# A change to a kernel

A Trainium2 kernel in raw Bass. Each change is traced through the code before it is run; then its result is given, and at the end why.

## The inputs

From the reference program:

~~~python
kernel_name = 'mk_gnn_ffn_d2_gnn_r16_4bb171'
~~~

The reference program's inputs, by name, type and shape:

~~~text
x: float32 [6250, 256]
src: int32 [100000]
dst: int32 [100000]
edge_attr_4: float32 [100000, 4]
edge_weight: float32 [100000]
L0_gnn_W1: float32 [256, 512]
L0_gnn_b1: float32 [512]
L0_gnn_W2: float32 [512, 256]
L0_gnn_b2: float32 [256]
L0_ffn_router_w: float32 [8, 256]
L0_ffn_w1: float32 [8, 256, 256]
L0_ffn_b1: float32 [8, 256]
L0_ffn_w2: float32 [8, 256, 256]
L0_ffn_b2: float32 [8, 256]
L1_gnn_mlp_w: float32 [5, 512, 256]
L1_gnn_mlp_b: float32 [5, 256]
L1_gnn_ew1: float32 [5, 1, 128]
L1_gnn_ew2: float32 [5, 3, 128]
L1_gnn_bn_g: float32 [5, 256]
L1_gnn_bn_b: float32 [5, 256]
L1_ffn_W_gat: float32 [256, 16]
L1_ffn_att_src: float32 [4, 4]
L1_ffn_att_dst: float32 [4, 4]
L1_ffn_b_gat: float32 [16]
L1_ffn_ln_gamma: float32 [16]
L1_ffn_ln_beta: float32 [16]
L1_ffn_W1: float32 [4, 256, 512]
L1_ffn_b1: float32 [4, 512]
L1_ffn_W2: float32 [4, 512, 256]
L1_ffn_b2: float32 [4, 256]
L1_ffn_edge_index: int32 [2, 65536]
~~~

## The kernel

This version passes the check below. Parts that the changes do not touch are left out, as marked.

~~~python
from contextlib import ExitStack
import concourse.bass as bass
from concourse import mybir
F32 = mybir.dt.float32
I32 = mybir.dt.int32
BF16 = mybir.dt.bfloat16
F16 = mybir.dt.float16
F32R = mybir.dt.float32r
ALU = mybir.AluOpType
ACT = mybir.ActivationFunctionType
AX = mybir.AxisListType
ds = bass.ds
P = 128
N, D = 6250, 256
NT = -(-N // P)
NP = NT * P
FB = D // P
# ... lines 18 to 24 left out
GT = 7
NG = NT // GT
GW = GT * P
# ... lines 28 to 34 left out
HEADS, XD = 4, 4
HX = HEADS * XD
XB = 8
LN_EPS = 1e-5
BN_EPS = 1e-5
BIG = 1e30
START = 1
TW = D + 4
AW = HEADS + HX
TRI = 3 * HEADS
GAW = AW + TRI // 2
# ... lines 46 to 53 left out
RA, RC, RD = 3, 6, 2
# ... lines 55 to 63 left out
NQ = LQ + HQ
LP = -(-(LQ + NT - 1) // SU) * SU
HP = -(-(-(-HEAVY // P) + HK - 1) // SU) * SU
NPR = LP + HP
assert NQ % SU == 0 and LP == LQ + NT - 1 and HEAVY <= HW_N * E1 // NT and NPR <= 1024 and HP < 512
PAIR_ROW, PAIR_SLOT, PAIR_LAND, PAIR_FREE = 32, NPR, 2 * NPR, 2 * NPR + NPR // U
# ... lines 70 to 83 left out
    def __init__(self, eng, sem, base=0):
        self.eng, self.sem, self.n = eng, sem, base
    def __call__(self, ins, wait=True):
# ... lines 87 to 90 left out
def hold(eng):
    eng.nop(nofuse=True)
class Shared:
    pass
class Space:
    def __init__(self, nc, ctx, sems, name):
        self.nc, self.ctx, self.sems, self.name = nc, ctx, sems, name
    def sb(self, name, shape, dt=F32):
        return self.ctx.enter_context(self.nc.sbuf_tensor(f"{self.name}_{name}", shape, dt))[:]
    def ps(self, name, shape):
        return self.ctx.enter_context(self.nc.psum_tensor(f"{self.name}_{name}", shape, F32))[:]
    def sem(self, name, dma=False, pool_dma=False):
        handle = self.nc.alloc_semaphore(f"{self.name}_{name}")
        if not pool_dma:
            self.sems.append(handle)
        if not (dma or pool_dma):
            self.nc.sync.sem_inc(handle, START)
        return handle
class Sort:
    def __init__(self, sp, sh, T, nchunks, key, rec, row, cw, one, cuts=(), keys=NT, win=None,
                 by_dve=None):
        parts, self.one, self.keys, self.by_dve = P, one, keys, keys if by_dve is None else by_dve
        self.sh, self.parts, self.T, self.nchunks = sh, parts, T, nchunks
        self.cuts = [0, *cuts, T]
        self.key, self.rec, self.row, self.cw, self.counts = key, rec, row, cw, None
# ... lines 116 to 125 left out
        self.after = sp.sb("after", [lanes, nchunks])
# ... lines 127 to 133 left out
        self.link, self.summed, self.turned = sp.sem("link"), sp.sem("summed"), sp.sem("turned")
# ... lines 135 to 140 left out
    def dve(self, nc, dve):
        self.dve_keys(nc, dve)
        self.dve_places(nc, dve)
    def dve_keys(self, nc, dve):
        link = Chain(dve, self.link)
# ... lines 146 to 171 left out
        sh, parts, before, keys = self.sh, self.parts, self.begun_at, self.by_dve
# ... lines 173 to 180 left out
        link, keys = Chain(dve, self.link, before + keys), self.keys
# ... lines 182 to 206 left out
        sh = self.sh
# ... lines 208 to 217 left out
        sh, parts, n_t, before = self.sh, self.parts, t1 - t0, link.n
# ... lines 219 to 245 left out
        link = Chain(dve, self.link, before + keys * per)
# ... lines 247 to 257 left out
    def pe(self, nc, pe):
        sh, parts = self.sh, self.parts
        pe.wait_ge(self.counted, START + 1)
        nc.tensor.matmul(self.earlier, sh.below[0:parts, :], self.count, start=True, stop=True)
        nc.tensor.matmul(self.all, sh.ones[0:parts, :], self.count, start=True, stop=True).then_inc(self.summed, 1)
        self._tables_pe(nc, pe)
    def _tables_pe(self, nc, pe):
        sh = self.sh
# ... lines 266 to 278 left out
        self.by, self.srcs = sp.sb("by", [P, T]), srcs
# ... lines 280 to 285 left out
        self.marks, self.cum, self.low = sp.sb("marks", [P, 3, keys]), sp.sb("cum", [P, keys]), sp.sb("low", [P, keys])
# ... lines 287 to 294 left out
        self.total, self.before = sp.sb("total", [P, 1]), self.sums[:, self.spare + 8:self.spare + 9]
# ... lines 296 to 302 left out
        sh, row = self.sh, slice(PAIR_ROW, PAIR_ROW + 1)
# ... lines 304 to 341 left out
        sh, keys, row = self.sh, self.keys, slice(PAIR_ROW, PAIR_ROW + 1)
        ends = self.ends[:, 1:keys + 1]
        last, cut, begin = (self.marks[:, n, :] for n in range(3))
# ... lines 345 to 407 left out
        nc.tensor.matmul(self.before, self.sh.below, self.total, start=True, stop=True).then_inc(self.ranked, 1)
    def _tables_pe(self, nc, pe):
        sh = self.sh
# ... lines 411 to 426 left out
        for n, (k0, k1, _, _, c0, c1) in enumerate(self.PARTS):
# ... lines 428 to 430 left out
    def __init__(self, sp, T, row, rec, table, last_lanes=P):
        self.T, self.row, self.rec, self.table, self.last_lanes = T, row, rec, table, last_lanes
        self.written = [sp.sem(f"written{h}", pool_dma=True) for h in range(RINGS)]
# ... lines 434 to 459 left out
    def __init__(self, sp, nchunks, nodes, table, width, place=True):
        self.table, self.width = table, width
        self.turns = nchunks // SU
        self.nodes = nodes
        self.rows = [sp.sb(f"rows{s}", [P, U, width]) for s in range(S)] if place else None
        self.here = [sp.sem(f"here{s}", pool_dma=True) for s in range(S)]
        self.used = sp.sem("used")
# ... lines 467 to 477 left out
    def __init__(self, sp, sh, g, edges, cw, agg, agge=None, place=True, by=None):
        self.by = by
        self.sh, self.g, self.edges, self.cw, self.agg, self.agge = sh, g, edges, cw, agg, agge
# ... lines 481 to 484 left out
        self.added = [sp.sem(f"added{u}") for u in range(U)]
# ... lines 486 to 547 left out
        rows = sort_tables[PAIR_ROW:PAIR_ROW + 1, :].bitcast(I32)
# ... lines 549 to 555 left out
        self.raw = sp.sb("raw", [P, SU, RC])
        self.raw_here = [sp.sem(f"raw_here{s}", dma=True) for s in range(S)]
        self.landed, self.copied, self.attr_made = sp.sem("landed"), sp.sem("copied"), sp.sem("attr_made")
# ... lines 559 to 590 left out
        it = pairs_before(l) // SU + i
# ... lines 592 to 660 left out
        self.sh, self.table = sh, table
        self.windows, self.end = tables[:, PAIR_KEY:PAIR_KEY + HP], tables[:, PAIR_END:PAIR_END + HK]
        self.source, self.cell = take(P, HP), take(P, HP)
# ... lines 664 to 666 left out
        self.kept = [take(P, GCODES // 2).bitcast(F16) for _ in range(2)]
# ... lines 668 to 671 left out
        self.stored = [sp.sem(f"stored{j}", dma=True) for j in range(2)]
# ... lines 673 to 732 left out
class Dense:
# ... lines 734 to 738 left out
    LOADS = GROUPS * QUARTERS
# ... lines 740 to 746 left out
        self.sh, self.table, self.blocks, self.bank = sh, table, blocks, banks
# ... lines 748 to 758 left out
        self.here = [sp.sem(f"dense_here{j}", dma=True) for j in range(self.SLOTS)]
        self.cut, self.split = sp.sem("dense_cut"), sp.sem("dense_split")
# ... lines 761 to 853 left out
def group_rows(table, g):
    return table[ds(g * GW, GW), :].rearrange("(t p) d -> p t d", p=P)
# ... lines 856 to 859 left out
        self.sh, self.tok, self.x0, self.both, self.x2 = sh, sh.agg, x0, both, x2
        self.first, self.router, self.mixture = first, router, mixture
        self.w1, self.w2 = sp.sb("w1", [P, XB, FB, self.HB2 * P]), sp.sb("w2", [P, XB * self.HB2, D])
        self.b1, self.b2 = sp.sb("b1", [P, XB * self.HB2]), sp.sb("b2", [P, XB, D])
        weights = sp.sb("weights", [P, FB * self.HB1 * P + self.HB1 * D])
# ... lines 865 to 871 left out
        self.xn = spare(P, GT, D)
        self.c1, self.c2 = spare(P, self.HB1), spare(P, D)
        self.head = spare(P, FB, XB)
        self.logits, self.share = spare(P, NT, XB), spare(P, NT, XB)
        self.stats, self.mv = [spare(P, GT, 6) for _ in range(2)], [spare(P, GT, 2) for _ in range(2)]
        self.rstd = [spare(P, GT) for _ in range(2)]
        self.pre = [sp.ps(f"pre{j}", [P, 512])[:, 0:HW] for j in range(self.PRES)]
        banks = [sp.ps(f"y{j}", [P, 512]) for j in range(self.SLOTS2)]
        self.y, self.prod = [bank[:, 0:D] for bank in banks], banks[self.SLOTS2 - 1]
        self.turn = sp.ps("turn", [P, 512])[:, 0:D]
        self.first_here, self.head_here = sp.sem("first_here", dma=True), sp.sem("head_here", dma=True)
# ... lines 883 to 892 left out
        self.both_done, self.head_done, self.logit_kept = sp.sem("both_done"), sp.sem("head_done"), sp.sem("logit_kept")
        self.stated, self.aggred = sp.sem("stated"), sp.sem("aggred")
        self.var_done, self.root_done, self.inverted = sp.sem("var_done"), sp.sem("root_done"), sp.sem("inverted")
        self.xn_done, self.turned, self.kept = sp.sem("xn_done"), sp.sem("turned"), sp.sem("kept")
        self.link = sp.sem("link")
# ... lines 898 to 901 left out
        w1, b1, w2, b2 = self.first
# ... lines 903 to 912 left out
        w1, b1, w2, b2 = self.mixture
# ... lines 914 to 928 left out
        def load(g):
            sp.dma_start(self.acc2[g % 3], group_rows(self.both, g)).then_inc(self.base_here[g % 3], 16)
# ... lines 931 to 944 left out
        sh = self.sh
# ... lines 946 to 1121 left out
        stats, mv, rstd = self.stats[k % 2], self.mv[k % 2], self.rstd[k % 2]
# ... lines 1123 to 1132 left out
        mv, rstd = self.mv[k % 2], self.rstd[k % 2]
# ... lines 1134 to 1207 left out
class LastFfn:
    def __init__(self, sp, sh, tok, HB, w1, b1, w2, b2, share, base, out, parts, take):
        self.tok, self.HB, self.d, self.share, self.base, self.out = tok, HB, (w1, b1, w2, b2), share, base, out
# ... lines 1211 to 1213 left out
        self.w1, self.w2 = sp.sb("w1", [P, FB, HB * P]), sp.sb("w2", [P, HB, D])
        self.b1, self.b2 = sp.sb("b1", [P, HB]), sp.sb("b2", [P, D])
# ... lines 1216 to 1218 left out
        self.loaded = sp.sem("loaded", dma=True)
        self.here, self.stored = ([sp.sem(f"{n}{j}", dma=True) for j in range(2)] for n in ("here", "stored"))
# ... lines 1221 to 1254 left out
    def pe(self, nc, pe):
        HB = self.HB
# ... lines 1257 to 1294 left out
    def dve(self, nc, dve):
        terms = len(self.parts) + 1
        dve.wait_ge(self.loaded, 4 * 16)
        for g in range(NG):
            acc = self.acc[g % 2]
            dve.wait_ge(self.here[g % 2], (g // 2 + 1) * 16 * terms)
            for n in range(terms):
                for s in range(GT):
# ... lines 1303 to 1305 left out
                    if n + 1 < terms:
                        of, weight = self.old[n][g % 2][:, s, :], self.parts[n][1][:, t, :]
                    else:
                        of, weight = self.b2, self.share[:, t, :]
# ... lines 1310 to 1316 left out
class Norm:
    def __init__(self, sp, sh, src, normed=None, both=None, tok=None, head=None, head_out=None, add=None,
                 summed=None, depth=2):
# ... lines 1320 to 1350 left out
    def sp(self, nc, sp):
        def load(g, j):
            sp.dma_start(self.x[j % self.depth], group_rows(self.src, g)).then_inc(self.here[j % self.depth], 16)
# ... lines 1354 to 1424 left out
    def pe(self, nc, pe):
        if self.add is None and self.tok is None:
            return
        for g in range(0, NG):
# ... lines 1429 to 1437 left out
            def head(t):
# ... lines 1439 to 1445 left out
            for t in range(GT):
                j = t % 2
                pe.wait_ge(self.xn_done, START + g * GT + t + 1)
                pe.wait_ge(self.copied[j], START + g * (4 - j) + t // 2)
# ... lines 1450 to 1452 left out
                ins.then_inc(self.turned, 1)
# ... lines 1454 to 1457 left out
    def act(self, nc, act):
        for g in range(0, NG):
            if self.add is not None:
                act.wait_ge(self.add_turned, START + g * GT)
                for f in range(FB):
                    ins = nc.scalar.activation(self.raw[:, f, :], self.add[:, f, ds(g * GW, GW)], ACT.Identity,
                                               bias=self.sh.shift[:, f:f + 1], scale=self.sh.scale[:, f:f + 1])
                ins.then_inc(self.applied, 1)
            act.wait_ge(self.var_done, START + g + 1)
            nc.scalar.activation(self.rstd, self.rstd, ACT.Sqrt).then_inc(self.root_done, 1)
            for t in range(GT if self.tok is not None else 0):
                j = t % 2
                act.wait_ge(self.turned, START + g * GT + t + 1)
                if self.head is not None:
                    act.wait_ge(self.head_done, START + g * GT)
# ... lines 1473 to 1478 stand in the diff
    def __init__(self, sp, sh, win, rec, out):
        self.sh, self.win, self.rec, self.place, self.out = sh, win, rec, rec[:, :, 1], out
        bf = mybir.dt.bfloat16
# ... lines 1482 to 1484 left out
        self.low, self.dinv = sp.sb("low", [NT, P]), sp.sb("dinv", [NT, P])
        bank = sp.ps("bank", [P, 512])
        self.deg, self.col = bank[0:NT, 0:P], bank[:, P:P + NT]
        self.squared, self.made, self.counted = sp.sem("squared"), sp.sem("made"), sp.sem("counted")
        self.floored, self.some_done, self.root_done = sp.sem("floored"), sp.sem("some_done"), sp.sem("root_done")
        self.inverted = sp.sem("inverted")
        self.dinv_done, self.turned = sp.sem("dinv_done"), sp.sem("turned")
        self.stored = sp.sem("stored", dma=True)
    def columns(self, i):
        return min(self.COLS, E1T - i * self.COLS)
    def dve_end(self, nc, dve):
# ... lines 1496 to 1498 left out
        nc.vector.tensor_scalar(self.low, self.deg, 1.0, None, ALU.min).then_inc(self.floored, 1)
        nc.vector.tensor_scalar(self.dinv, self.deg, 1.0, None, ALU.max).then_inc(self.some_done, 1)
        dve.wait_ge(self.root_done, START + 1)
        nc.vector.reciprocal(self.dinv, self.dinv).then_inc(self.inverted, 1)
        dve.wait_ge(self.floored, START + 1)
        dve.wait_ge(self.inverted, START + 1)
        nc.vector.tensor_tensor(self.dinv, self.dinv, self.low, ALU.mult).then_inc(self.dinv_done, 1)
# ... lines 1506 to 1530 left out
    def act(self, nc, act):
        for i in range(self.STEPS):
            self.act_step(nc, act, i)
        act.wait_ge(self.some_done, START + 1)
        nc.scalar.activation(self.dinv, self.dinv, ACT.Sqrt).then_inc(self.root_done, 1)
    def sp(self, nc, sp):
        sp.wait_ge(self.dinv_done, START + 1)
        sp.dma_start(self.out, self.dinv).then_inc(self.stored, 16)
        sp.wait_ge(self.stored, 16)
class LayerWeights:
    def __init__(self, sp, mlp_w, mlp_b, ew1, ew2, bn_g, bn_b):
# ... lines 1542 to 1550 left out
    def dve(self, nc, dve):
        nc.vector.memset(self.ewt, 0.0).then_inc(self.ew_clear, 1)
# ... lines 1553 to 1565 left out
class Layers:
# ... lines 1567 to 1571 left out
    def __init__(self, sp, sh, scat, edges, pairs, table, blocks, given):
# ... lines 1573 to 1624 left out
    def act(self, nc, act):
# ... lines 1626 to 1635 left out
        def normalise(l):
            act.wait_ge(self.bn_ready, START + l)
            for m in range(self.TILES):
                for f in range(FB):
                    here = sh.h[:, f, m * HW:(m + 1) * HW]
                    ins = nc.scalar.activation(here, here, ACT.Relu, bias=sh.shift[:, f:f + 1],
                                               scale=sh.scale[:, f:f + 1])
# ... lines 1643 to 1746 left out
    def dve(self, nc, dve):
# ... lines 1748 to 1793 left out
        def spread(l, m, n):
            dve.wait_ge(self.relu_done, START + l * self.TILES + m + 1)
            for o in range(FB):
                ins = nc.vector.bn_stats(self.stats[:, o, m, :], sh.h[:, o, m * HW:m * HW + n])
            return ins
# ... lines 1799 to 1834 left out
class Shares:
    def __init__(self, sp, v, E, all_first, share, tiles=None):
        self.v, self.E, self.all_first, self.share = v, E, all_first, share
        if tiles is None:
            tiles = [sp.sb(n, [P, NT, E]) for n in ("rank", "cmp", "ex")] + [sp.sb(n, [P, NT]) for n in ("most", "total")]
        self.rank, self.cmp, self.ex, self.most, self.total = tiles
        self.low_done, self.ex_done = sp.sem("gate_low"), sp.sem("gate_ex")
    def dve(self, nc, dve, link):
        E = self.E
        wide = lambda x: x.rearrange("p (t o) -> p t o", o=1).to_broadcast([P, NT, E])
        link(nc.vector.tensor_reduce(self.most, self.v, AX.X, ALU.max))
        nc.vector.tensor_tensor(self.ex, self.v, wide(self.most), ALU.subtract).then_inc(self.low_done, 1)
# ... lines 1847 to 1857 left out
    def act(self, nc, act):
        act.wait_ge(self.low_done, START + 1)
        nc.scalar.activation(self.ex, self.ex, ACT.Exp).then_inc(self.ex_done, 1)
class Tail:
    EARLY, ALL = 2, 3
    HB = 4
# ... lines 1864 to 1868 left out
    ALL_STEPS = NC2 // V
    HOTS = 4
    FROM = 512 % AW
    NEAR = [0, 2, 4, 6, None, 9, 10, 12, 13, 14]
# ... lines 1873 to 1880 stand in the diff
        self.all = flat[:, 0:NC2 * AW].rearrange("p (c w) -> p c w", w=AW)
# ... lines 1882 to 1892 stand in the diff
        self.R = U * TRI
        self.spreads = [sp.sb(f"spreads{j}", [self.R, HEADS, P], BF16) for j in range(2)]
        self.sel = sp.sb("sel", [self.R, U, P], BF16)
        self.sel_f = self.prod.rearrange("p t h -> p (t h)")[0:self.R, 0:U * P].rearrange("p (u n) -> p u n", u=U)
        self.of_head, self.of_head_i = sp.sb("of_head", [self.R, HEADS]), sp.sb("of_head_i", [self.R, HEADS], I32)
        spent = [self.w1[e].rearrange("p f h -> p (f h)").bitcast(BF16) for e in range(self.HOTS // 2)]
# ... lines 1899 to 1910 left out
        self.pay, self.pay_rest = [sp.sb(f"pay{h}", [P, V, AW]) for h in range(2)], sp.sb("pay_rest", [P, V, AW])
        self.pay3 = [sp.sb(f"pay3_{h}", [P, 3, V, AW], BF16) for h in range(2)]
        self.node3 = sp.sb("node3", [P, NT, 3, 2 * HEADS], BF16)
        self.acc = sp.ps("acc", [P, 1024])
        self.bank = [sp.ps("bank", [P, 512]), self.acc[:, 0:512]]
        self.tr = sp.ps("tr", [P, 512])
        self.pre = [sp.ps(f"pre{h}", [P, 512]) for h in range(2)]
        self.y = [sp.ps(f"y{h}", [P, 512]) for h in range(2)]
# ... lines 1919 to 1929 stand in the diff
        self.lifted = sp.sem("lifted")
        self.tr_done, self.spread_ready, self.spread = sp.sem("tr_done"), sp.sem("spread_ready"), sp.sem("spread")
        self.reduced, self.made, self.consts = sp.sem("reduced"), sp.sem("made"), sp.sem("consts")
# ... lines 1933 to 1935 left out
        self.var_done, self.root_done = sp.sem("var_done"), sp.sem("root_done")
        self.gate = Shares(sp, sp.sb("scores", [P, NT, XD]), XD, False, share)
    def pieces(self, j):
        total = self.EARLY * self.UNIT
        return [divmod(n, self.UNIT) for n in range(j * total // self.PER, (j + 1) * total // self.PER)]
# ... lines 1941 to 1951 stand in the diff
                hold(sp)
                sp.dma_start(group_rows(self.ys[e], g), self.keep).then_inc(self.y_stored, 16)
        for g in range(0, NG):
            sp.wait_ge(self.y_kept, START + (self.unit(g, self.EARLY) + 1) * GT)
            hold(sp)
            sp.dma_start(group_rows(self.ys[self.EARLY], g), self.keep).then_inc(self.y_stored, 16)
        sp.wait_ge(self.y_stored, START + NG * self.ALL * 16)
    def pool(self, nc, pool):
        nc.gpsimd.memset(self.sel_f, 1.0).then_inc(self.consts, 1)
        nc.gpsimd.iota(self.of_head_i, [[-1, HEADS]], base=0, channel_multiplier=1).then_inc(self.made, 1)
        pool.wait_ge(self.consts, START + 1)
        nc.gpsimd.affine_select(out=self.sel_f, in_=self.sel_f, compare_op=ALU.is_ge, fill=0.0, base=0,
                                pattern=[[-TRI, U], [0, P]], channel_multiplier=1).then_inc(self.consts, 1)
# ... lines 1965 to 1972 stand in the diff
                if i:
                    pool.wait_ge(self.lifted, START + (i - 1) * S + s + 1)
                    pool.wait_ge(self.kept, START + (i - 1) * S + s + 1)
                    hold(pool)
                for u in range(U):
                    c = (i * S + s) * U + u
                    nc.gpsimd.indirect_dma_start(
                        out=self.rows[s][:, u, :], out_offset=None, in_=self.table,
# ... lines 1981 to 1983 left out
    def act(self, nc, act):
        sh = self.sh
        def arrived(g, j):
            k = g * self.PER + j
            act.wait_ge(self.tr_done, START + k + 1)
            act.wait_ge(self.spread, START + (k - 1) * U if not isinstance(k, int) or k else START)
            for a in range(HEADS):
                ins = nc.scalar.activation(self.spreads[j % 2][:, a, :], self.tr[0:self.R, 0:P], ACT.Copy,
                                           scale=self.of_head[:, a:a + 1])
            ins.then_inc(self.spread_ready, 1)
        def lift(g, j):
# ... lines 1995 to 1997 left out
            nc.scalar.copy(self.thirds[j % 2], self.rows[s][:, :, AW:GAW].bitcast(BF16)).then_inc(self.lifted, 1)
            nc.scalar.copy(self.all[:, ds(k * U, U), :], self.rows[s][:, :, 0:AW]).then_inc(self.kept, 1)
        def experts(g, pieces):
            for e, n in pieces:
                at = self.unit(g, e)
                if n < self.UP:
# ... lines 2004 to 2007 left out
                    nc.scalar.activation(self.hid[:, b, m * HW:(m + 1) * HW], self.pre[n % 2][:, 0:HW], ACT.Gelu,
                                         bias=self.b1[:, e * self.HB + b:e * self.HB + b + 1]).then_inc(self.gelu_done, 1)
# ... lines 2010 to 2163 left out
    def _max(self, nc, dve, c, w, red):
        dve.wait_ge(self.reduced, START + c + 2)
        dve.wait_ge(self.maxed, START + c)
        to = self.top[:, ds(w, 1), :]
        nc.vector.tensor_tensor(to, to, red, ALU.max).then_inc(self.maxed, 1)
# ... lines 2169 to 2192 stand in the diff
            link(nc.vector.tensor_scalar(self.off[:, a, :], sh.ident, -BIG, None, ALU.mult))
        link(nc.vector.tensor_copy(self.b2q[:, :, 0, :], self.b2))
        link(nc.vector.tensor_tensor(self.b2r, self.b2, self.b2q[:, :, 0, :], ALU.subtract))
        link(nc.vector.tensor_copy(self.b2q[:, :, 1, :], self.b2r))
        link(nc.vector.tensor_tensor(self.b2q[:, :, 2, :], self.b2r, self.b2q[:, :, 1, :], ALU.subtract))
        link(nc.vector.tensor_scalar(self.b2s, self.b2q[:, :, 0, :], sh.ident[0:3, 0:1], None, ALU.mult))
        for q in range(1, 3):
            link(nc.vector.scalar_tensor_tensor(self.b2s, self.b2q[:, :, q, :], sh.ident[0:3, q:q + 1], self.b2s,
                                                ALU.mult, ALU.add))
        link(nc.vector.tensor_copy(self.top, source))
        nc.vector.sem_inc(self.reduced, 1)
        nc.vector.sem_inc(self.consts, 1)
        def matrices(g, j):
            k = g * self.PER + j
            if not isinstance(k, int) or k > 1:
                dve.wait_ge(self.spread, START + (k - 1) * U)
# ... lines 2209 to 2212 left out
            ins.then_inc(self.cold_ready, 1)
# ... lines 2214 to 2261 left out
        def cut(k, h, part):
            pay, rest, pay3 = self.pay[h], self.pay_rest, self.pay3[h]
# ... lines 2264 to 2328 left out
class AddTurned:
    def __init__(self, sp, sh, table):
        self.sh, self.table = sh, table
        self.x = [sp.sb(f"x{j}", [P, D]) for j in range(2)]
        self.turn = sp.ps("turn", [P, 512])[:, 0:D]
        self.here = [sp.sem(f"here{j}", dma=True) for j in range(2)]
        self.turned, self.added = sp.sem("turned"), sp.sem("added")
    def sp(self, nc, sp):
        def load(t, j, n):
            sp.wait_ge(self.turned, START + t - 1) if n is None else sp.wait_ge(self.turned, START)
            hold(sp)
            sp.dma_start(self.x[j], self.table[ds(t * P, P), :]).then_inc(self.here[j], 16)
# ... lines 2341 to 2355 left out
    def dve(self, nc, dve, t):
        dve.wait_ge(self.turned, START + t + 1)
        hold(dve)
        to = self.sh.agg[:, :, ds(t * P, P)]
        nc.vector.tensor_tensor(to, to, self.turn.rearrange("p (f n) -> p f n", f=FB), ALU.add).then_inc(self.added, 1)
# ... lines 2361 to 2449 left out
def program(nc, x, src, dst, edge_attr_4, edge_weight, L0_gnn_W1, L0_gnn_b1, L0_gnn_W2, L0_gnn_b2, L0_ffn_router_w,
# ... lines 2451 to 2459 left out
    blocks = nc.dram_tensor("blocks", [NT, P, HCODES], F16, kind="Internal").ap()
    parts_y = [table(f"part_y{e}", [NP, D]) for e in range(Tail.ALL)]
    lanes = lambda lst: lst.rearrange("(p c) w -> p (c w)", p=P)
    with ExitStack() as whole:
# ... lines 2464 to 2479 left out
            def take(parts, *shape):
                n = 1
                for d in shape:
                    n *= d
                piece = flat[0:parts, at[0]:at[0] + n]
                at[0] += n
                return piece if len(shape) == 1 else piece.rearrange("p (t w) -> p t w", w=shape[1])
# ... lines 2487 to 2610 left out
                def _(dve):
                    nc.vector.memset(one, 1.0).then_inc(one_made, 1)
                    dve.wait_ge(one_made, START + 1)
                    dve.wait_ge(src_here, 2 * 16)
                    dve.wait_ge(ready, START + 1)
                    sort.dve(nc, dve)
                @block.tensor
                def _(pe):
                    pe.wait_ge(ready, START + 1)
                    sort.pe(nc, pe)
# ... lines 2621 to 2630 left out
                    def _(sp):
                        norm.sp(nc, sp)
                    @block.scalar
                    def _(act):
                        norm.act(nc, act)
                        sortC.act(nc, act)
                    @block.gpsimd
                    def _(pool):
                        scatA.pool(nc, pool, FIRST_A, E1T)
                        scatA.pool_done(pool)
# ... lines 2641 to 2649 left out
                    def _(pe):
                        sortC.pe_keys(nc, pe)
                        sortD.pe(nc, pe)
                        sortC.pe(nc, pe)
# ... lines 2654 to 2663 left out
                def _(sp):
                    sp.dma_start(edges.rearrange("p c w -> p (c w)"), lanes(listA)).then_inc(here, 16)
                    add.sp(nc, sp)
                    deg.sp(nc, sp)
                @block.scalar
                def _(act):
                    deg.act(nc, act)
                @block.gpsimd
                def _(pool):
                    pool.wait_ge(here, 16)
                    hold(pool)
                    for i in range(0, g.turns):
                        for s in range(S):
                            g.pool_set(nc, pool, i, s)
# ... lines 2678 to 2711 left out
                def _(sp):
                    ffn.sp_load(nc, sp)
                    ffn.sp(nc, sp)
                @block.scalar
                def _(act):
                    ffn.act(nc, act)
                @block.tensor
                def _(pe):
                    ffn.pe(nc, pe)
                @block.vector
                def _(dve):
                    if ones is not None:
                        tile, done = ones
                        nc.vector.memset(tile, 1.0).then_inc(done, 1)
                        dve.wait_ge(done, START + 1)
                    ffn.dve(nc, dve)
                if pool_part is not None:
                    @block.gpsimd
                    def _(pool):
                        pool_part(pool)
        listed_here = Space(nc, whole, [], "listed").sem("here", pool_dma=True)
        def grow_rows(space):
            row = lambda a: a.rearrange("(o m) -> o m", o=1)
# ... lines 2735 to 2740 left out
                def _(sp):
                    grow.sp(nc, sp)
                @block.scalar
                def _(act):
                    grow.act(nc, act)
                @block.gpsimd
                def _(pool):
                    scatC.pool(nc, pool, 0, E1T, grow.reached)
                    scatC.pool_done(pool)
                    nc.gpsimd.dma_start(listed.rearrange("p c w -> p (c w)"), lanes(listC)).then_inc(listed_here, 16)
                    scatD.pool(nc, pool, 0, GROW_D)
                @block.tensor
                def _(pe):
                    grow.pe(nc, pe)
                @block.vector
                def _(dve):
                    grow.dve(nc, dve)
            sh.h, sh.agg = sh.agg, sh.h
        def messages(space):
            sp_ = space("msg")
            edges = sp_.sb("edges", [P, NQ], I32)
# ... lines 2762 to 2766 left out
            with ExitStack() as part:
                space2 = lambda n: Space(nc, part, sp_.sems, "msg_" + n)
                take = cut(sh.agg)
                listed = take(P, NQ, RC)
                source, cell = take(P, HP), take(P, HP)
                spread = Spread(space2("spread"), sh, take, listed[:, :, 1], listed.bitcast(I32)[:, :, 0],
# ... lines 2773 to 2775 left out
                    def _(sp):
                        sp.dma_start(sh.dinv_row, dinv.rearrange("t p -> (t p)").partition_broadcast(P)).then_inc(here, 16)
                        given.sp(nc, sp)
                        sp.wait_ge(here, 16)
                    @block.scalar
                    def _(act):
                        act.wait_ge(listed_here, 16)
                        hold(act)
                        nc.scalar.copy(edges, listed.bitcast(I32)[:, :, 0])
                    @block.gpsimd
                    def _(pool):
                        nc.gpsimd.iota(spread.lane, [[1, 1]], base=0, channel_multiplier=1,
                                       allow_small_or_imprecise_dtypes=True).then_inc(spread.numbered, 1)
                        scatD.pool(nc, pool, GROW_D, GROW_D + SPREAD_D)
                    @block.tensor
                    def _(pe):
                        pe.wait_ge(listed_here, 16)
                        spread.pe(nc, pe)
                    @block.vector
                    def _(dve):
                        given.dve(nc, dve)
                        dve.wait_ge(listed_here, 16)
                        hold(dve)
                        spread.dve(nc, dve)
# ... lines 2800 to 2803 left out
                    def _(sp):
                        build.sp(nc, sp)
                    @block.scalar
                    def _(act):
                        build.act(nc, act)
                    @block.gpsimd
                    def _(pool):
                        scatD.pool(nc, pool, GROW_D + SPREAD_D, GROW_D + SPREAD_D + BUILD_D, build.reached)
                    @block.tensor
                    def _(pe):
                        build.pe(nc, pe)
                    @block.vector
                    def _(dve):
                        build.dve(nc, dve)
# ... lines 2818 to 2821 left out
                def _(sp):
                    layers.sp(nc, sp)
                @block.scalar
                def _(act):
                    layers.act(nc, act)
                @block.gpsimd
                def _(pool):
                    layers.pool(nc, pool)
                @block.tensor
                def _(pe):
                    layers.pe(nc, pe)
                @block.vector
                def _(dve):
                    layers.dve(nc, dve)
        def last_mixture(space):
            sp_ = space("gat")
            share = sp_.sb("share", [P, NT, XD])
            with ExitStack() as part:
                space2 = lambda n: Space(nc, part, sp_.sems, "gat_" + n)
                q = space2("in")
                h16, edges = q.sb("h16", [P, NT, HX]), q.sb("edges", [P, NC2, RD])
                w1 = [q.sb(f"w1_{e}", [P, FB, Tail.HB * P]) for e in range(Tail.ALL)]
# ... lines 2844 to 2869 stand in the diff
                            scatD.pool_done(pool)
                            nc.gpsimd.sem_inc(listed, 1)
                        @block.scalar
                        def _(act):
# ... lines 2874 to 2887 stand in the diff
                    def _(sp):
                        tail.sp(nc, sp)
                    @block.gpsimd
                    def _(pool):
                        tail.pool(nc, pool)
                    @block.scalar
                    def _(act):
                        tail.act(nc, act)
                    @block.tensor
                    def _(pe):
                        tail.pe(nc, pe)
                    @block.vector
                    def _(dve):
                        tail.dve(nc, dve)
# ... lines 2902 to 2929 left out
~~~

## The check

Each version is built for the chip and then run in the instruction-level simulator with its race detector on. The run must end, and the outputs must be finite and agree with the reference within bounds. A version can fail by a data race, a semaphore race, a deadlock, NaN or inf, wrong values, a read of memory that it has not written, or a refusal by the build. The simulator fills memory that was never written with NaN and refuses most reads of bytes that still belong to an earlier tile.

## Change 1, to the kernel above

~~~diff
--- before.py
+++ after.py
@@ -1473,6 +1473,179 @@
                     nc.scalar.copy(self.slot[:, t, :], self.turn[2 + j][:, 0:D]).then_inc(self.slotted, 1)
                 nc.scalar.copy(self.tok[:, :, ds((g * GT + t) * P, P)],
                                self.turn[2 + j][:, 0:D].rearrange("p (f n) -> p f n", f=FB)).then_inc(self.copied[j], 1)
+class LastNorm:
+    BUFS = 3
+    def __init__(self, sp, sh, src, head, h16, known, summed, table, take):
+        self.sh, self.src, self.head, self.h16, self.summed, self.table = sh, src, head, h16, summed, table
+        self.att, self.row, self.prod, self.node, self.low = known
+        self.x = [take(P, GT, D) for _ in range(self.BUFS)]
+        two = lambda name, shape: [sp.sb(f"{name}{j}", shape) for j in range(2)]
+        self.xn, self.raw = [take(P, GT, D) for _ in range(2)], [take(P, FB, GW) for _ in range(2)]
+        self.stats, self.mv, self.rstd = two("stats", [P, GT, 6]), two("mv", [P, GT, 2]), two("rstd", [P, GT])
+        self.turn_in = [sp.ps(f"turn_in{j}", [P, 512]) for j in range(2)]
+        self.turn_out = [sp.ps(f"turn_out{j}", [P, 512]) for j in range(4)]
+        self.heads = [sp.ps(f"heads{j}", [P, 512]) for j in range(2)]
+        self.here = [sp.sem(f"here{j}", dma=True) for j in range(self.BUFS)]
+        self.stored, self.rows_stored = sp.sem("stored", dma=True), sp.sem("rows_stored", dma=True)
+        self.head_here, self.att_here = sp.sem("head_here", dma=True), sp.sem("att_here", dma=True)
+        self.applied, self.add_turned, self.added = sp.sem("applied"), sp.sem("add_turned"), sp.sem("added")
+        self.var_done, self.root_done, self.link = sp.sem("var_done"), sp.sem("root_done"), sp.sem("link")
+        self.xn_done, self.turned, self.copied = sp.sem("xn_done"), sp.sem("turned"), sp.sem("copied")
+        self.head_done, self.head_used, self.row_ready = sp.sem("head_done"), sp.sem("head_used"), sp.sem("row_ready")
+    def sp(self, nc, sp, head, att, weights):
+        def load(g):
+            j = g % self.BUFS
+            if g >= self.BUFS:
+                sp.wait_ge(self.stored, (g - self.BUFS + 1) * 16)
+                sp.wait_ge(self.xn_done, START + (g - self.BUFS + 1) * GT)
+                hold(sp)
+            sp.dma_start(self.x[j], group_rows(self.src, g)).then_inc(self.here[j], 16)
+        def store_rows(g):
+            sp.wait_ge(self.row_ready, START + g + 1)
+            hold(sp)
+            sp.dma_start(group_rows(self.table, g), self.row[:, g * GT:(g + 1) * GT, :]).then_inc(self.rows_stored, 16)
+        load(0)
+        sp.dma_start(self.head, head.rearrange("(f p) m -> p f m", p=P)).then_inc(self.head_here, 16)
+        load(1)
+        for n, of in enumerate(att):
+            sp.dma_start(self.att[:, n, :], of.partition_broadcast(P)).then_inc(self.att_here, 16)
+        load(2)
+        for g in range(NG):
+            sp.wait_ge(self.added, START + (g + 1) * GT)
+            hold(sp)
+            sp.dma_start(group_rows(self.summed, g), self.x[g % self.BUFS]).then_inc(self.stored, 16)
+            if g and g + 2 < NG:
+                load(g + 2)
+            if g > 1:
+                store_rows(g - 2)
+            weights(sp, g)
+        store_rows(NG - 2)
+        store_rows(NG - 1)
+        sp.wait_ge(self.stored, NG * 16)
+        sp.wait_ge(self.rows_stored, NG * 16)
+    def act(self, nc, act):
+        def apply(g):
+            if g > 1:
+                act.wait_ge(self.add_turned, START + (g - 1) * GT)
+            for f in range(FB):
+                ins = nc.scalar.activation(self.raw[g % 2][:, f, :], self.sh.h[:, f, g * GW:(g + 1) * GW], ACT.Identity,
+                                           bias=self.sh.shift[:, f:f + 1], scale=self.sh.scale[:, f:f + 1])
+            ins.then_inc(self.applied, 1)
+        apply(0)
+        apply(1)
+        for g in range(NG):
+            act.wait_ge(self.var_done, START + g + 1)
+            nc.scalar.activation(self.rstd[g % 2], self.rstd[g % 2], ACT.Sqrt).then_inc(self.root_done, 1)
+            for n in range(g * GT, (g + 1) * GT):
+                act.wait_ge(self.turned, START + n + 1)
+                nc.scalar.copy(self.sh.h[:, :, n * P:(n + 1) * P],
+                               self.turn_out[n % 4][:, 0:D].rearrange("p (f n) -> p f n", f=FB)).then_inc(self.copied, 1)
+            if g + 2 < NG:
+                apply(g + 2)
+    def pe(self, nc, pe):
+        ident = self.sh.ident
+        def bring(g):
+            pe.wait_ge(self.applied, START + g + 1)
+            for t in range(GT):
+                n = g * GT + t
+                if n > 1:
+                    pe.wait_ge(self.added, START + n - 1)
+                for f in range(FB):
+                    ins = nc.tensor.transpose(self.turn_in[n % 2][:, f * P:(f + 1) * P],
+                                              self.raw[g % 2][:, f, t * P:(t + 1) * P], ident)
+                ins.then_inc(self.add_turned, 1)
+        def back(g, t):
+            n = g * GT + t
+            pe.wait_ge(self.xn_done, START + n + 1)
+            if n > 3:
+                pe.wait_ge(self.copied, START + n - 3)
+            for f in range(FB):
+                ins = nc.tensor.transpose(self.turn_out[n % 4][:, f * P:(f + 1) * P],
+                                          self.xn[g % 2][:, t, f * P:(f + 1) * P], ident)
+            ins.then_inc(self.turned, 1)
+        def heads(g, t):
+            n = g * GT + t
+            pe.wait_ge(self.copied, START + n + 1)
+            if t == 0 and g > 1:
+                pe.wait_ge(self.head_used, START + g - 1)
+            for f in range(FB):
+                ins = nc.tensor.matmul(self.heads[g % 2][:, t * 64:t * 64 + HX], self.sh.h[:, f, n * P:(n + 1) * P],
+                                       self.head[:, f, :], start=(f == 0), stop=(f == FB - 1))
+            ins.then_inc(self.head_done, 1)
+        bring(0)
+        pe.wait_ge(self.head_here, 16)
+        for g in range(NG):
+            if g + 1 < NG:
+                bring(g + 1)
+            for t in range(GT):
+                back(g, t)
+                if t > 1:
+                    heads(g, t - 2)
+            heads(g, GT - 2)
+            heads(g, GT - 1)
+    def dve(self, nc, dve):
+        link = Chain(dve, self.link)
+        def add(g):
+            x = self.x[g % self.BUFS]
+            dve.wait_ge(self.here[g % self.BUFS], (g // self.BUFS + 1) * 16)
+            for t in range(GT):
+                n = g * GT + t
+                dve.wait_ge(self.add_turned, START + n + 1)
+                nc.vector.tensor_tensor(x[:, t, :], x[:, t, :], self.turn_in[n % 2][:, 0:D], ALU.add).then_inc(self.added, 1)
+        def spread(g):
+            j, x = g % 2, self.x[g % self.BUFS]
+            dve.wait_ge(self.added, START + (g + 1) * GT)
+            if g > 1:
+                dve.wait_ge(self.xn_done, START + (g - 1) * GT)
+            hold(dve)
+            for t in range(GT):
+                ins = nc.vector.bn_stats(self.stats[j][:, t, :], x[:, t, :])
+            link(ins)
+            hold(dve)
+            for t in range(GT):
+                ins = nc.vector.bn_aggr(self.mv[j][:, t, :], self.stats[j][:, t, :])
+            link(ins)
+            nc.vector.tensor_scalar(self.rstd[j], self.mv[j][:, :, 1], LN_EPS, None, ALU.add).then_inc(self.var_done, 1)
+        def normalise(g):
+            j, x = g % 2, self.x[g % self.BUFS]
+            dve.wait_ge(self.root_done, START + g + 1)
+            link(nc.vector.reciprocal(self.rstd[j], self.rstd[j]))
+            if g > 1:
+                dve.wait_ge(self.turned, START + (g - 1) * GT)
+                hold(dve)
+            for t in range(GT):
+                nc.vector.tensor_scalar(self.xn[j][:, t, :], x[:, t, :], self.mv[j][:, t, 0:1], self.rstd[j][:, t:t + 1],
+                                        ALU.subtract, ALU.mult).then_inc(self.xn_done, 1)
+        def rows(g):
+            here = slice(g * GT, (g + 1) * GT)
+            h16, row, prod, rest = self.h16[:, here], self.row[:, here], self.prod[:, here], self.low[:, here]
+            across = lambda n: self.att[:, n:n + 1, :].to_broadcast([P, GT, HX])
+            by_head = lambda x: x.rearrange("p t (h x) -> p t h x", h=HEADS)
+            dve.wait_ge(self.head_done, START + (g + 1) * GT)
+            link(nc.vector.tensor_copy(h16, self.heads[g % 2][:, 0:GT * 64].rearrange("p (t m) -> p t m", t=GT)[:, :, 0:HX]))
+            nc.vector.sem_inc(self.head_used, 1)
+            for n, to in ((0, row[:, :, 0:HEADS]), (1, self.node[:, here, 0:HEADS])):
+                link(nc.vector.tensor_tensor(prod, h16, across(n), ALU.mult))
+                link(nc.vector.tensor_reduce(to, by_head(prod), AX.X, ALU.add))
+            source, thirds = row[:, :, 0:HEADS], row[:, :, AW:GAW].bitcast(BF16)
+            link(nc.vector.tensor_copy(row[:, :, HEADS:AW], h16))
+            link(nc.vector.tensor_copy(thirds[:, :, 0:HEADS], source))
+            link(nc.vector.tensor_tensor(rest, source, thirds[:, :, 0:HEADS], ALU.subtract))
+            link(nc.vector.tensor_copy(thirds[:, :, HEADS:2 * HEADS], rest))
+            nc.vector.tensor_tensor(thirds[:, :, 2 * HEADS:TRI], rest, thirds[:, :, HEADS:2 * HEADS],
+                                    ALU.subtract).then_inc(self.row_ready, 1)
+        add(0)
+        spread(0)
+        dve.wait_ge(self.att_here, 5 * 16)
+        for g in range(NG):
+            if g + 1 < NG:
+                add(g + 1)
+            normalise(g)
+            if g + 1 < NG:
+                spread(g + 1)
+            if g:
+                rows(g - 1)
+        rows(NG - 1)
 class Degree:
     COLS = 16
     STEPS = -(-E1T // COLS)
@@ -1873,8 +2046,8 @@
     FAR = [1, 3, 5, 7, 8, None, 11, None, None, None]
     assert STEPS * V * NG == NC2 and STEPS == len(NEAR) == len(FAR)
     assert PER * NG == SETS and PER % S == 0 and HOTS == 2 * EARLY
-    def __init__(self, sp, sh, h16, table, edges, cw, share, d, weights, ys, room):
-        self.sh, self.h16, self.table, self.edges, self.cw, self.d = sh, h16, table, edges, cw, d
+    def __init__(self, sp, sh, h16, table, edges, cw, share, known, weights, ys, room):
+        self.sh, self.h16, self.table, self.edges, self.cw = sh, h16, table, edges, cw
         self.share, self.ys = share, ys
         self.w1, self.w2, self.b1, self.b2 = weights
         flat = sh.agg.rearrange("p f n -> p (f n)")
@@ -1882,11 +2055,8 @@
         self.hid = room[:, 0:self.HB * GW].rearrange("p (b n) -> p b n", b=self.HB)
         self.keep = room[:, self.HB * GW:(self.HB + FB) * GW].rearrange("p (t d) -> p t d", t=GT)
         self.rows = [sp.sb(f"rows{s}", [P, U, GAW]) for s in range(S)]
-        self.att = sp.sb("att", [P, 5, HX])
-        self.row = sp.sb("row", [P, NT, GAW])
-        self.prod = sp.sb("prod", [P, NT, HX])
-        self.node = sp.sb("node", [P, NT, 2 * HEADS])
-        self.top, self.low = sp.sb("top", [P, NT, HEADS]), sp.sb("low", [P, NT, HEADS])
+        self.att, self.row, self.prod, self.node, self.low = known
+        self.top = sp.sb("top", [P, NT, HEADS])
         self.sums = sp.sb("sums", [P, NT, AW])
         self.cold = [sp.sb(f"cold{j}", [P, U, P], BF16) for j in range(2)]
         self.off = sp.sb("off", [P, HEADS, P], BF16)
@@ -1919,11 +2089,10 @@
         halves = lambda bank: [bank[:, 0:D], bank[:, D:2 * D]]
         self.pt, self.pn = self.tr.bitcast(BF16), halves(self.bank[0])
         self.whole = self.acc[:, self.FROM:self.FROM + NT * AW].rearrange("p (t c) -> p t c", c=AW)
-        self.loaded, self.stored = sp.sem("loaded", dma=True), sp.sem("stored", dma=True)
         self.here = [sp.sem(f"here{s}", pool_dma=True) for s in range(S)]
-        names = ("link", "rows_ready", "kept", "cold_ready", "maxed", "hot2", "turn_done", "turn_kept",
+        names = ("link", "kept", "cold_ready", "maxed", "hot2", "turn_done", "turn_kept",
                  "nodes_done", "z_done", "ex_done", "split", "pay_done", "paid", "cleared")
-        (self.link, self.rows_ready, self.kept, self.cold_ready, self.maxed, self.hot2, self.turn_done,
+        (self.link, self.kept, self.cold_ready, self.maxed, self.hot2, self.turn_done,
          self.turn_kept, self.nodes_done, self.z_done, self.ex_done, self.split, self.pay_done, self.paid,
          self.cleared) = (sp.sem(n) for n in names)
         self.thirds = [sp.sb(f"thirds{j}", [P, U, TRI], BF16) for j in range(2)]
@@ -1941,11 +2110,6 @@
     def unit(self, g, e):
         return g * self.EARLY + e if e < self.EARLY else NG * self.EARLY + g
     def sp(self, nc, sp):
-        for n, src in enumerate(self.d):
-            sp.dma_start(self.att[:, n, :], src.partition_broadcast(P)).then_inc(self.loaded, 16)
-        sp.wait_ge(self.rows_ready, START + 1)
-        hold(sp)
-        sp.dma_start(self.table.rearrange("(t p) w -> p t w", p=P), self.row).then_inc(self.stored, 16)
         for g in range(0, NG):
             for e in range(self.EARLY):
                 sp.wait_ge(self.y_kept, START + (self.unit(g, e) + 1) * GT)
@@ -1965,8 +2129,6 @@
         pool.wait_ge(self.consts, START + 2)
         nc.gpsimd.affine_select(out=self.sel_f, in_=self.sel_f, compare_op=ALU.is_ge, fill=0.0, base=TRI - 1,
                                 pattern=[[TRI, U], [0, P]], channel_multiplier=-1).then_inc(self.made, 1)
-        pool.wait_ge(self.stored, 16)
-        hold(pool)
         nodes = lambda c: self.edges.bitcast(I32)[:, c, 0:1]
         for i in range(0, self.SETS // S):
             for s in range(S):
@@ -2169,24 +2331,13 @@
     def dve(self, nc, dve):
         sh = self.sh
         link = Chain(dve, self.link)
-        dve.wait_ge(self.loaded, 5 * 16)
         across = lambda n: self.att[:, n:n + 1, :].to_broadcast([P, NT, HX])
         by_head = lambda x: x.rearrange("p t (h x) -> p t h x", h=HEADS)
         dve.wait_ge(self.made, START + 2)
         link(nc.vector.tensor_copy(self.sel, self.sel_f))
         link(nc.vector.tensor_scalar(self.of_head_i, self.of_head_i, HEADS - 1, None, ALU.bitwise_and))
         link(nc.vector.tensor_scalar(self.of_head, self.of_head_i, 0.0, None, ALU.is_equal))
-        for n, to in ((0, self.row[:, :, 0:HEADS]), (1, self.node[:, :, 0:HEADS])):
-            link(nc.vector.tensor_tensor(self.prod, self.h16, across(n), ALU.mult))
-            link(nc.vector.tensor_reduce(to, by_head(self.prod), AX.X, ALU.add))
-        link(nc.vector.tensor_copy(self.row[:, :, HEADS:AW], self.h16))
-        source, rest = self.row[:, :, 0:HEADS], self.low
-        thirds = self.row[:, :, AW:GAW].bitcast(BF16)
-        link(nc.vector.tensor_copy(thirds[:, :, 0:HEADS], source))
-        link(nc.vector.tensor_tensor(rest, source, thirds[:, :, 0:HEADS], ALU.subtract))
-        link(nc.vector.tensor_copy(thirds[:, :, HEADS:2 * HEADS], rest))
-        nc.vector.tensor_tensor(thirds[:, :, 2 * HEADS:TRI], rest, thirds[:, :, HEADS:2 * HEADS],
-                                ALU.subtract).then_inc(self.rows_ready, 1)
+        source = self.row[:, :, 0:HEADS]
         link(nc.vector.tensor_copy(self.ident, sh.ident))
         link(nc.vector.tensor_copy(self.ones3, sh.ones[0:3, :]))
         for a in range(HEADS):
@@ -2844,26 +2995,33 @@
                 w2 = [q.sb(f"w2_{e}", [P, Tail.HB, D]) for e in range(Tail.ALL)]
                 b1, b2 = q.sb("b1", [P, Tail.ALL * Tail.HB]), q.sb("b2", [3, Tail.ALL, D])
                 here, edges_here, listed = q.sem("here", dma=True), q.sem("edges_here", dma=True), q.sem("listed")
+                known = [q.sb("att", [P, 5, HX]), q.sb("row", [P, NT, GAW]), q.sb("prod", [P, NT, HX]),
+                         q.sb("node", [P, NT, 2 * HEADS]), q.sb("low", [P, NT, HEADS])]
                 with ExitStack() as part1:
                     space3 = lambda n: Space(nc, part1, sp_.sems, "gat_" + n)
                     head = space3("head").sb("w", [P, FB, HX])
-                    norm = Norm(space3("norm"), sh, x2, tok=sh.h, head=head, head_out=h16, add=sh.h, summed=x3)
-                    with nc.Block() as block:
-                        @block.sync
-                        def _(sp):
-                            sp.dma_start(head, L1_ffn_W_gat.rearrange("(f p) m -> p f m", p=P)).then_inc(here, 16)
+                    norm = LastNorm(space3("norm"), sh, x2, head, h16, known, x3, nodesD, cut(sh.agg))
+                    def weights(sp, g):
+                        e = g - 1
+                        if 0 <= e < Tail.ALL:
+                            sp.dma_start(w1[e], L1_ffn_W1[e].rearrange("(f p) h -> p f h", p=P)).then_inc(here, 16)
+                            sp.dma_start(w2[e], L1_ffn_W2[e].rearrange("(b p) d -> p b d", p=P)).then_inc(here, 16)
+                        elif g == NG - 2:
                             sp.dma_start(b1, L1_ffn_b1[0:Tail.ALL].rearrange("e (b p) -> p (e b)", p=P),
                                          allow_slow_non_contiguous=True).then_inc(here, 16)
                             sp.dma_start(b2, L1_ffn_b2[0:Tail.ALL].partition_broadcast(3)).then_inc(here, 16)
-                            for e in range(Tail.ALL):
-                                sp.dma_start(w1[e], L1_ffn_W1[e].rearrange("(f p) h -> p f h", p=P)).then_inc(here, 16)
-                                sp.dma_start(w2[e], L1_ffn_W2[e].rearrange("(b p) d -> p b d", p=P)).then_inc(here, 16)
-                            norm.sp(nc, sp)
                             sp.wait_ge(listed, START + 1)
                             hold(sp)
                             sp.dma_start(edges.rearrange("p c w -> p (c w)"),
                                          lanes(listD)).then_inc(edges_here, 16)
+                    with nc.Block() as block:
+                        @block.sync
+                        def _(sp):
+                            norm.sp(nc, sp, L1_ffn_W_gat, [L1_ffn_att_src.rearrange("h x -> (h x)"),
+                                                           L1_ffn_att_dst.rearrange("h x -> (h x)"), L1_ffn_b_gat,
+                                                           L1_ffn_ln_gamma, L1_ffn_ln_beta], weights)
                             sp.wait_ge(edges_here, 16)
+                            sp.wait_ge(here, (2 + 2 * Tail.ALL) * 16)
                         @block.gpsimd
                         def _(pool):
                             scatD.pool(nc, pool, GROW_D + SPREAD_D + BUILD_D + FIRST_D + sum(PER_D), E2T)
@@ -2874,14 +3032,12 @@
                             norm.act(nc, act)
                         @block.tensor
                         def _(pe):
-                            pe.wait_ge(here, (3 + 2 * Tail.ALL) * 16)
                             norm.pe(nc, pe)
                         @block.vector
                         def _(dve):
                             norm.dve(nc, dve)
                 tail = Tail(space2("att"), sh, h16, nodesD, edges, cwD, share,
-                            [L1_ffn_att_src.rearrange("h x -> (h x)"), L1_ffn_att_dst.rearrange("h x -> (h x)"),
-                             L1_ffn_b_gat, L1_ffn_ln_gamma, L1_ffn_ln_beta], (w1, w2, b1, b2), parts_y,
+                            known, (w1, w2, b1, b2), parts_y,
                             rows[:, NC1:NP])
                 with nc.Block() as block:
                     @block.sync
~~~

### Trace

1. Hunks in the diff's order.
   - New class `LastNorm`: three `x`, two `xn` and two `raw` buffers from `take`; 8 PSUM banks (`turn_in` 2, `turn_out` 4, `heads` 2); one `here` semaphore per `x` buffer, and single `stored` and `rows_stored` semaphores.
   - `Tail.__init__`: takes `known` (att, row, prod, node, low); drops `d`, `loaded`, `stored`, `rows_ready`.
   - `Tail.sp`, `pool`, `dve`: drop the att loads, the table store with its waits, and the row arithmetic.
   - `last_mixture`: allocates `known` in `q`, builds `LastNorm`, moves the weight loads into `weights(sp, g)`, and drops the PE wait on `here`.

2. Space from `take`. N = 6250 gives NT = 49 and NP = 6272; GT = 7, NG = 7, GW = 896. Three `x` and two `xn` take 5 × 7 × 256 = 8960 words; two `raw` take 2 × 2 × 896 = 3584. The sum is 12544. `sh.agg` viewed flat holds FB × NP = 2 × 6272 = 12544 words, so the pieces fit exactly. `sh.h` is a different tensor. The PSUM tiles are `[P, 512]` in fp32, one bank each, 8 in all; any bank held by an enclosing scope is not printed.

3. PE and DVE over `turn_in`. Does the transpose for n = 2 overwrite a bank still being read? `pe.wait_ge(self.added, START + n - 1)` is START + 1, so add 0 is complete. For n = 24 it is START + 23, so add 22 is complete and bank 0 is free. For n = 48 it is START + 47. Closed.

4. `turn_out` and `heads`. `back` at n = 4 waits `copied` START + 1, the copy of n = 0 from the same bank. `heads` at g = 2 waits `head_used` START + 1, and `rows(0)` raises that after its linked copy from bank 0. Head columns are t × 64, ending at 6 × 64 + 16 = 400, within a bank. Each pair of f matmuls finishes before the next `start=True` in that bank, so the cleared bits touch no open group. Closed.

5. In-place `sh.h`. `apply(g + 2)` reads group g + 2 while the copies write group g. The read of group g precedes its own copy through `applied`, `add_turned`, `added`, `xn_done` and `turned`. `heads` reads after `copied` START + n + 1. The reuse of `raw` at g = 2 waits `add_turned` START + 7, all of group 0. Closed.

6. DVE statistics. `spread(2)` waits `xn_done` START + 7, so `normalise(0)` has finished with `mv[0]` and `rstd[0]`. `bn_aggr` follows a linked `bn_stats`. `var_done` and `root_done` order the square root. `normalise(2)` waits `turned` START + 7 before rewriting `xn[0]`. `rows` links each dependent step, and its last operation writes a third that no later `rows` call touches. Closed.

7. Deadlock. PE runs `bring(0)`, `bring(1)`, then `back(0, t)`; DVE runs `add(0)`, `spread(0)`, `add(1)`, `normalise(0)`. At g = 1 PE needs `applied` START + 3, which ACT gives after the group 0 copies. `heads` at g = 2 needs `rows(0)`, which DVE runs in its trip 1, and that trip's `spread(2)` needs only `bring(2)`, issued before `back(1, 0)`. Loading g = 6 happens at SP trip 4, before the wait on `listed` at trip 5. No cycle in the printed lines.

8. Counts. `here` in `weights`: g = 1, 2, 3 issue two loads each, g = 5 issues two, so 8 × 16; the wait is `(2 + 2 * Tail.ALL) * 16` = 128. `att_here` has five loads and waits 80. `head_here` has one and waits 16. `rows_stored` is waited only at 7 × 16, its full total. These waits need every increment, so no mixture of transfers can meet them early.

9. `stored`, run by hand. The lines are `sp.dma_start(group_rows(self.summed, g), self.x[g % self.BUFS]).then_inc(self.stored, 16)`, then `if g and g + 2 < NG: load(g + 2)`, and in `load`: `sp.wait_ge(self.stored, (g - self.BUFS + 1) * 16)`.
   - Trip 0: waits `added` START + 7, issues the store of `x[0]`; no load follows.
   - Trip 1: waits `added` START + 14, issues the store of `x[1]` on the same semaphore, then `load(3)` waits `stored` ≥ 16.
   - Then `load(3)` writes `x[0]`, the source of store 0.
   
   Can 16 arrive without store 0 having finished? Between store 0 and store 1 SP waits only on `added`, which DVE raises and which says nothing about store 0. Both stores may be in flight, and together they can give up to 32 increments. The wait for 16 is met by, say, 10 from store 0 and 6 from store 1.

10. Does issue from one queue order them? The Trainium skill's DMA page says that a transfer's increments come separately from up to 16 engines, that completion is not FIFO per issuing engine, and that two in-flight transfers sharing a semaphore let the lower threshold pass early; it asks for one semaphore per in-flight slot. Nothing else orders store 0 before `load(3)`: the `xn_done` START + 7 wait covers only DVE's reads of `x[0]`.

11. Does a later trip behave the same way? Trip 2: stores 0, 1 and 2 have been issued, and `load(4)` waits for 32 out of a possible 48. Trip 4: `load(6)` waits for 64 after five stores, out of 80. Every partial wait on `stored` leaves at least one newer store able to supply part of the count. The loads avoid this with `self.here[j]` per buffer, and `LastFfn` has `stored0` and `stored1`; in the printed lines, only `LastNorm`'s stores share one semaphore with partial thresholds.

12. `Tail`. With its store gone, the gather from `self.table` needs the rows to be in DRAM: `norm.sp` ends with `sp.wait_ge(self.rows_stored, NG * 16)` inside the previous block. `att`, `row`, `node` and `low` are written by `LastNorm` under the same handles. `sel_f` reuses `prod` in the next block, after the last `rows`. The uses of `self.d` or `self.stored` in left-out lines cannot be seen.

13. Weighing. Space, counts, PSUM reuse and progress close. The remaining fault is step 9: the wait in `load(3)` can be met by increments of store 0 and store 1 mixed, and the same structure recurs for loads 4, 5 and 6. Whether a data race on `x[0]` between store 0's read and `load(3)`'s write follows is left open; the ambiguous wait comes first. The forecast is a semaphore race on `stored` at `load(3)`.

Verdict before the run: it fails with a semaphore race (chance of passing: 12 in 100).

### Result

The version failed with a semaphore race.

~~~text
SemaphoreRace: PE (I-200125) waits for semaphore $169 gat_norm_applied >= 2, which can be met by SP (I-199849) (incremented it to 1), Activation (I-199992) (incremented it to 2) and also by Activation (I-199992) (incremented it to 2), Activation (I-199994) (incremented it to 3): on hardware the wait may pass after either.
~~~

## Trying a fix

PE's wait is `bring(0)`, `applied` >= START + 1 = 2. It should count SP's START increment and `apply(0)`. But `apply` waits only `if g > 1`, so `apply(0)` and `apply(1)` can together give 2 without SP's. `LastNorm.act` set this off. Here ACT can first be ordered after SP's START increments. Waiting on `row_ready`, the last allocated, also covers `add_turned`; PE and DVE follow through `applied` and `add_turned`. `Tail` likewise lost its ordering with the `loaded` and `stored` waits; `gate.ex_done`, its last printed allocation, restores it for DVE and Pool. Separately, step 9's `stored` mixture can be cured with one semaphore per buffer; `here[j]` can count load and store alternately.

~~~diff
--- before.py
+++ after.py
@@ -1487,5 +1487,5 @@
         self.heads = [sp.ps(f"heads{j}", [P, 512]) for j in range(2)]
         self.here = [sp.sem(f"here{j}", dma=True) for j in range(self.BUFS)]
-        self.stored, self.rows_stored = sp.sem("stored", dma=True), sp.sem("rows_stored", dma=True)
+        self.rows_stored = sp.sem("rows_stored", dma=True)
         self.head_here, self.att_here = sp.sem("head_here", dma=True), sp.sem("att_here", dma=True)
         self.applied, self.add_turned, self.added = sp.sem("applied"), sp.sem("add_turned"), sp.sem("added")
@@ -1497,5 +1497,5 @@
             j = g % self.BUFS
             if g >= self.BUFS:
-                sp.wait_ge(self.stored, (g - self.BUFS + 1) * 16)
+                sp.wait_ge(self.here[j], g // self.BUFS * 32)
                 sp.wait_ge(self.xn_done, START + (g - self.BUFS + 1) * GT)
                 hold(sp)
@@ -1514,5 +1514,5 @@
             sp.wait_ge(self.added, START + (g + 1) * GT)
             hold(sp)
-            sp.dma_start(group_rows(self.summed, g), self.x[g % self.BUFS]).then_inc(self.stored, 16)
+            sp.dma_start(group_rows(self.summed, g), self.x[g % self.BUFS]).then_inc(self.here[g % self.BUFS], 16)
             if g and g + 2 < NG:
                 load(g + 2)
@@ -1522,5 +1522,6 @@
         store_rows(NG - 2)
         store_rows(NG - 1)
-        sp.wait_ge(self.stored, NG * 16)
+        for j in range(self.BUFS):
+            sp.wait_ge(self.here[j], len(range(j, NG, self.BUFS)) * 32)
         sp.wait_ge(self.rows_stored, NG * 16)
     def act(self, nc, act):
@@ -1532,4 +1533,5 @@
                                            bias=self.sh.shift[:, f:f + 1], scale=self.sh.scale[:, f:f + 1])
             ins.then_inc(self.applied, 1)
+        act.wait_ge(self.row_ready, START)
         apply(0)
         apply(1)
@@ -1588,5 +1590,5 @@
         def add(g):
             x = self.x[g % self.BUFS]
-            dve.wait_ge(self.here[g % self.BUFS], (g // self.BUFS + 1) * 16)
+            dve.wait_ge(self.here[g % self.BUFS], (g // self.BUFS * 2 + 1) * 16)
             for t in range(GT):
                 n = g * GT + t
@@ -2130,4 +2132,6 @@
         nc.gpsimd.affine_select(out=self.sel_f, in_=self.sel_f, compare_op=ALU.is_ge, fill=0.0, base=TRI - 1,
                                 pattern=[[TRI, U], [0, P]], channel_multiplier=-1).then_inc(self.made, 1)
+        pool.wait_ge(self.gate.ex_done, START)
+        hold(pool)
         nodes = lambda c: self.edges.bitcast(I32)[:, c, 0:1]
         for i in range(0, self.SETS // S):
@@ -2332,4 +2336,5 @@
         sh = self.sh
         link = Chain(dve, self.link)
+        dve.wait_ge(self.gate.ex_done, START)
         across = lambda n: self.att[:, n:n + 1, :].to_broadcast([P, NT, HX])
         by_head = lambda x: x.rearrange("p t (h x) -> p t h x", h=HEADS)
~~~

SP raises the START values in allocation order, and the first `row_ready` increment from DVE depends on ACT, so ACT's new wait has one source and cannot deadlock. Each `here[j]` then alternates: DVE waits 16, 48, 80; reloads wait 32 and 64; the ends are 96, 64, 64. No semaphore is added. The main risk is another ordering in left-out `Tail` lines that rested on the removed waits, or a data race that the first message hid. Chance of passing: 72 in 100.

The patched version passed the check.

The run confirms that the patched set passes the check; it was not run on a chip, and no hunk was tested alone. The `row_ready` wait cures the ordering, and `here[j]` cures step 9's mixture. The `Tail` waits rest on a guess at left-out lines and add order without a shown need: printed lines already put Pool after `consts` START and DVE after `made` START. They hold Pool's gathers, and all of DVE's work in `Tail`, until `ex_done` START.

## Why change 1 failed

`Space.sem` lets SP give each such semaphore its START. PE's wait counts that START and `apply(0)`'s increment. The increment of `apply(1)`, which it does not count, was ordered neither after the wait nor after SP's START, so it could stand in for the START. The checker refuses a wait that different increments can meet. Before the change, `Norm.act` waited on `add_turned` first. By the code a chip is not harmed here: any two of the increments include one from ACT, ACT is strict FIFO by the Trainium skill's PSUM page, and a late START only delays PE.

The trace in hindsight. The forecast of a semaphore race was right, but by a wrong cause: steps 9 to 11 decided it on `stored`, while the message names `applied`. Step 13 is false in "The remaining fault is step 9" and in "a semaphore race on `stored` at `load(3)`". Steps 5 and 7 used `applied` without asking how its START is ordered.

The arithmetic of steps 9 to 11 holds (16 of 32, 32 of 48, 64 of 80), and the Trainium skill's DMA page supports that such a wait can pass early on a chip. Step 10's "Nothing else orders store 0 before `load(3)`" goes too far: within one ring, that is one queue of one DMA engine, a later packet's write comes after an earlier packet's read. Nothing is ordered across engines, so `x[0]` is exposed only where the store and the load put the same bytes on different engines. The message does not settle it, and no run here shows it alone. The patched version does not have it, since each `here[j]` counts one load and one store in turn. Step 11's "only `LastNorm`'s stores" says nothing of left-out lines.

To carry over. When a semaphore gets its starting value from one engine and counted increments from another, and the waiting engine is not already ordered after the starting one, check each increment that a wait does not count and that could stand in for one it counts: it must be ordered after the wait, or after all that the wait counts, the starting one included. Look above all where a rewrite makes a first-trip wait conditional.
